# A change to a kernel

A Trainium2 kernel in raw Bass. Each change is traced through the code before it is run; then its result is given, and at the end why.

## The inputs

The reference program's inputs, by name, type and shape:

~~~text
x: float32 [8, 512, 1024]
ctx_2048: float32 [8, 512, 1024]
g_xattn: float32 [1]
g_ffn: float32 [1]
L0_xattn_time_decay: float32 [1024]
L0_xattn_time_first: float32 [1024]
L0_ffn_conv_w: float32 [1024, 2]
L0_ffn_Wq: float32 [1024, 512]
L0_ffn_Wk: float32 [1024, 512]
L0_ffn_Wv: float32 [1024, 1024]
L0_ffn_Wg: float32 [1024, 1024]
L0_ffn_router_w: float32 [16, 64, 2]
L0_ffn_Wout: float32 [1024, 1024]
~~~

## The kernel

This version passes the check below. Parts that the changes do not touch are left out, as marked.

~~~python
from contextlib import ExitStack
import concourse.bass as bass
from concourse import mybir
F32 = mybir.dt.float32
I32 = mybir.dt.int32
F16 = mybir.dt.float16
BF16 = mybir.dt.bfloat16
ALU = mybir.AluOpType
ACT = mybir.ActivationFunctionType
AX_X = mybir.AxisListType.X
P = 128
NB = 8
TT = P // NB
SEG = TT + 1
C = 1024
KC = C // P
# ... lines 17 to 19 left out
HALF = C // 2
H = 16
DK = 32
DV = 64
BLK = 32
NBLK = P // BLK
HG = 4
# ... lines 27 to 32 left out
HEAD_BOUND = float(DV) ** 0.5
# ... lines 34 to 38 left out
G_TOP = 2.0 ** 14
UNITS = ("v0", "v1", "q", "k", "g0", "g1", "o0", "o1")
UV, UQ, UK, UG, UO = 0, 2, 3, 4, 6
ROWS = (len(UNITS), 0, 1, 2, 3, len(UNITS) + 1, 4, 5, 6, 7)
def flamingo_layer(nc, x, ctxt, g_xattn, g_ffn, decay_cols, first_cols, conv_cols, w_q, w_k, w_v, w_g,
# ... lines 44 to 48 left out
    with ExitStack() as ctx:
        def sb(name, shape, dt=F32):
            return ctx.enter_context(nc.sbuf_tensor(name, shape, dt))
        def bank(name):
            return ctx.enter_context(nc.psum_tensor(name, [P, HALF], F32))
        def sem(name):
            return ctx.enter_context(nc.semaphore(name))
        NU = len(UNITS)
        UW = KC * HALF
        big = sb("big", [P, 2 * UW * NU + 4 * UW], F16)
        def hi_of(u):
            return big[:, 2 * UW * u:2 * UW * u + UW]
        def lo_of(u):
            return big[:, 2 * UW * u + UW:2 * UW * (u + 1)]
        def stage_of(u):
            return big[:, 2 * UW * u + UW:2 * UW * (u + 1) + UW].bitcast(F32)
        work = big[:, 2 * UW * NU:].bitcast(F32)
        x_ring = sb("x_ring", [P, 4, C])
# ... lines 67 to 71 left out
        fb = sb("fb", [P, C])
        h_hi = sb("h_hi", [P, C], F16)
        h_lo = sb("h_lo", [P, C], F16)
        o_sb = work[:, 0:C]
        g_split = work[:, C:2 * C].bitcast(F16)
        v = work[:, 2 * C:3 * C]
        route = work[:, 3 * C:3 * C + HALF // 2].bitcast(BF16)
# ... lines 79 to 84 stand in the diff
        k_sb = work[:, 4 * C + HALF:5 * C]
        rot_q = work[:, 5 * C:5 * C + HALF]
        rot_k = work[:, 5 * C + HALF:6 * C]
        probs, same_m = rot_q, rot_k
        sg = work[:, 6 * C:7 * C]
        gt_hi, gt_lo = g_split[:, 0:C], g_split[:, C:2 * C]
        tmp = work[:, 7 * C:8 * C]
# ... lines 92 to 104 stand in the diff
        sin2 = sb("sin2", [P, DK])
        cnt_c = sb("cnt_c", [P, 1])
        small = sb("small", [P, 378])
        at = [0]
        def col(n):
            at[0] += n
            return small[:, at[0] - n:at[0]]
# ... lines 112 to 114 left out
        mx = col(len(UNITS) + 2)
        sw = col(len(UNITS) + 2)
        inv = col(len(UNITS))
        tg = col(2)
        base = col(2)
# ... lines 120 to 131 left out
        coef = col(H)
        ctmp = col(H)
        ossq = col(H)
        ftmp = col(H)
        fac = col(H)
        gmx = col(1)
        grc = col(1)
# ... lines 139 to 154 stand in the diff
            ("max_done", "wsum_done", "bound_diag", "bound_row", "wbound_all", "wscale_done", "whi_done", "wlo_done"))
        s_router, s_base = sem("router_loaded"), sem("base_done")
# ... lines 157 to 159 left out
        s_qp, s_kp, s_vp, s_gp, s_up = sem("q_proj"), sem("k_proj"), sem("v_proj"), sem("g_proj"), sem("out_proj")
# ... lines 161 to 172 left out
        s_z, s_z2, s_pre, s_h, s_hhi, s_hlo = (sem(n) for n in
# ... lines 174 to 176 left out
        s_qt, s_kt = sem("q_transposed"), sem("k_transposed")
        s_dlp, s_dlc, s_dl = sem("logits_matmul"), sem("logits_copied"), sem("route_logits")
# ... lines 179 to 186 stand in the diff
            ("sign_part", "sign_done", "tanh_done", "prob_done", "cum_done", "coef_done"))
        s_sm = sem("dve_small")
# ... lines 189 to 192 left out
        s_tc, s_tp = sem("by_time_copied"), sem("by_time_transposed")
# ... lines 194 to 201 left out
        block = ctx.enter_context(nc.Block())
# ... lines 203 to 221 left out
        def after(eng, s, value):
            if not isinstance(value, int) or value > 0:
                eng.wait_ge(s, value)
# ... lines 225 to 248 left out
        def _(sp):
            def load_x(j, slot):
                sp.dma_start(x_ring[:, slot, :], x[:, bass.ds(j * TT, TT), :]).then_inc(s_x, 16)
            def load_v(j):
                sp.dma_start(vx[:, :], ctxt[:, bass.ds(j * TT, TT), :]).then_inc(s_vl, 16)
            def load_unit(u):
                sp.dma_start(stage_of(u).rearrange("p (k n) -> p k n", k=KC),
                             w_src[u].rearrange("(k p) n -> p k n", p=P)).then_inc(s_w[u], 16)
            load_x(0, 0)
            for dst, src in ((dk, decay_cols), (eu, first_cols), (cw0, conv_cols[0]), (cw1, conv_cols[1]),
                             (ident[:, :], identity), (tg[:, 0:1], g_xattn.to_broadcast([P, 1])),
                             (tg[:, 1:2], g_ffn.to_broadcast([P, 1]))):
                sp.dma_start(dst, src).then_inc(s_const, 16)
# ... lines 262 to 271 stand in the diff
            for u in range(2, 5):
                load_unit(u)
            sp.wait_ge(s_xnp, 2)
# ... lines 275 to 277 left out
            sp.wait_ge(s_vm, 2 * KC)
            def step(i, slot, main, nxt, nxt2, prev, prev2):
                if prev2 and not prev:
                    for g in range(2):
                        part = slice(g * HALF, (g + 1) * HALF)
# ... lines 283 to 301 left out
        def _(pe):
            def transposes(dst, src, s, order):
                for n in range(4):
                    last = nc.tensor.transpose(order(dst[:, n * P:(n + 1) * P]), src[:, n * P:(n + 1) * P], ident[:, :])
                last.then_inc(s, 1)
            def project(dst, a_hi, a_lo, u, s, part=None, before_last=None):
                chunks = range(KC) if part is None else range(part * KC // 2, (part + 1) * KC // 2)
                for kc in chunks:
                    hi, lo = (a[:, kc * P:(kc + 1) * P] for a in (a_hi, a_lo))
                    nc.tensor.matmul(dst[:, :], hi, hi_of(u)[:, kc * HALF:(kc + 1) * HALF], start=(kc == 0), stop=False)
                    nc.tensor.matmul(dst[:, :], hi, lo_of(u)[:, kc * HALF:(kc + 1) * HALF], start=False, stop=False)
                    if before_last is not None and kc == KC - 1:
                        before_last()
                    last = nc.tensor.matmul(dst[:, :], lo, hi_of(u)[:, kc * HALF:(kc + 1) * HALF], start=False, stop=(kc == KC - 1))
                if part != 0:
                    last.then_inc(s, 1)
            def unit_ready(u):
                if u in (UV, UV + 1):
                    pe.wait_ge(s_vhi, KC * (u - UV + 1))
                    pe.wait_ge(s_vlo, KC * (u - UV + 1))
                else:
                    pe.wait_ge(s_whi, 2 * (u - UQ + 1))
                    wait_lo(pe, u)
# ... lines 325 to 353 stand in the diff
                unit_ready(UQ)
                project(ps_g[0], h_hi, h_lo, UQ, s_qp, 0)
                bound_row(5)
                project(ps_g[0], h_hi, h_lo, UQ, s_qp, 1)
                unit_ready(UK)
                project(ps_g[1], h_hi, h_lo, UK, s_kp, 0)
# ... lines 360 to 365 stand in the diff
                pe.wait_ge(s_q, 1)
                project(ps_g[0], h_hi, h_lo, UV, s_vp)
                sign_sums(0)
                unit_ready(UV + 1)
                pe.wait_ge(s_k, 1)
                project(ps_g[1], h_hi, h_lo, UV + 1, s_vp)
                bound_row(7)
                unit_ready(UG)
                pe.wait_ge(s_vc, 1)
                project(ps_g[0], h_hi, h_lo, UG, s_gp)
                xn_transposes(1, True)
                unit_ready(UG + 1)
# ... lines 378 to 389 stand in the diff
                    bank_free(i, 0, prev2)
                    after(pe, s_hlo, 2 * i + 1)
# ... lines 392 to 406 stand in the diff
                    after(pe, s_sgn, i + 1)
                    after(pe, s_th, 2 * i + 1)
                    after(pe, s_vc, 2 * i + 1)
                    project(ps_g[0], h_hi, h_lo, UG, s_gp)
                if prev:
# ... lines 412 to 443 left out
            def route_products(i):
                after(pe, s_hlo, 2 * (i + 1))
                for a in (h_hi, h_lo):
                    for kc in range(KC):
                        rows = slice(kc % 4 * 2 * H, (kc % 4 + 1) * 2 * H)
                        last = nc.tensor.matmul(ps_t[1][rows, 0:P], w_route_hl[:, kc * 2 * H:(kc + 1) * 2 * H],
                                                a[:, kc * P:(kc + 1) * P], start=(a is h_hi and kc < 4),
                                                stop=(a is h_lo and kc >= 4))
                last.then_inc(s_dlp, 1)
            def route_logits(i):
# ... lines 454 to 461 stand in the diff
            def sign_sums(i):
                after(pe, s_sgn, i + 1)
                nc.tensor.matmul(ps_t[0][:, 0:H], causal_m[:, :], sgn, start=True, stop=True).then_inc(s_cump, 1)
            def xn_transposes(n, main):
                for g in range(2):
                    after(pe, s_xn, 2 * n + g + 1)
                    if main:
                        after(pe, s_sgp, n)
                        after(pe, s_th, 2 * n - 1)
                        after(pe, s_cum, n)
                    transposes(ps_t[g], vx[:, g * HALF:(g + 1) * HALF], s_xnp, by_batch)
# ... lines 473 to 476 left out
            def scores(i):
                for h in range(H):
                    tokens = slice(h * BLK, (h + 1) * BLK)
                    for n in range(NBLK):
                        dims = slice(n * BLK, (n + 1) * BLK)
                        last = nc.tensor.matmul(ps_s[0][dims, tokens], k_sb[dims, tokens], q_sb[dims, tokens],
                                                start=True, stop=True)
                last.then_inc(s_sp, 1)
            def values_ready(i, g):
                after(pe, s_p, i + 1)
                after(pe, s_vc, 2 * i + g + 1)
                after(pe, s_gtlo, 2 * (i - 1) + g + 1)
                after(pe, s_gthi, 2 * (i - 1) + g + 1)
            def values(i, g):
                for h in range(8 * g, 8 * g + 8):
                    for n in range(NBLK):
                        rows = slice(n * BLK, (n + 1) * BLK)
                        last = nc.tensor.matmul(ps_o[g][rows, (h - 8 * g) * DV:(h - 8 * g + 1) * DV],
                                                probs[rows, h * BLK:(h + 1) * BLK], v[rows, h * DV:(h + 1) * DV],
                                                start=True, stop=True)
                last.then_inc(s_op, 1)
            def bound_row(n):
                pe.wait_ge(s_diag, n + 1)
                after(pe, s_wall, n)
                nc.tensor.matmul(row_bank(n)[:, 0:P], ones, diag, start=True, stop=True).then_inc(s_row, 1)
            def rows_by_time(src, width, count):
                pe.wait_ge(s_tc, count)
                nc.tensor.transpose(ps_t[0][0:width, 0:P], src, ident[:, :]).then_inc(s_tp, 1)
                pe.wait_ge(s_tc, count + 1)
# ... lines 506 to 509 left out
            bound_row(0)
            rows_by_time(turn[:, P:P + 2 * DK + 1], 2 * DK + 1, 1)
            rows_by_time(causal_m[:, :], P, 3)
            pe.wait_ge(s_tc, 5)
# ... lines 514 to 537 stand in the diff
            A = nc.scalar.activation
# ... lines 539 to 541 left out
            A(dk, dk, ACT.Exp, scale=-1.0).then_inc(s_ca, 1)
            act.wait_ge(s_cv, 10)
            A(eu, eu, ACT.Exp).then_inc(s_ca, 1)
            A(tg[:, 0:1], tg[:, 0:1], ACT.Tanh, scale=-1.0).then_inc(s_ca, 1)
            A(tg[:, 1:2], tg[:, 1:2], ACT.Tanh).then_inc(s_ca, 1)
            A(cw_abs[:, 0:KC], cw0, ACT.Abs).then_inc(s_ca, 1)
            A(sgn[:, 0:KC], cw1, ACT.Abs).then_inc(s_ca, 1)
            def tokens_by_time():
                act.wait_ge(s_tables, 16 * 4)
                A(turn[:, P:P + DK], cos2[:, :], ACT.Copy).then_inc(s_tcc, 1)
# ... lines 552 to 558 left out
                A(cos2[:, :], ps_t[1][:, 0:DK], ACT.Copy).then_inc(s_tcc, 1)
                A(sin2[:, :], ps_t[1][:, DK:2 * DK], ACT.Copy).then_inc(s_tcc, 1)
                act.wait_ge(s_tcc, 4)
                A(cnt_c[:, :], ps_t[1][:, 2 * DK:2 * DK + 1], ACT.Copy).then_inc(s_tc, 1)
                act.wait_ge(s_tp, 3)
                A(turn[:, 0:P].rearrange("p (t b) -> p t b", b=NB), by_time(ps_t[0][:, 0:P]), ACT.Copy).then_inc(s_tc, 1)
                act.wait_ge(s_tp, 4)
                A(causal_m[:, :].rearrange("p (t b) -> p t b", b=NB), by_time(ps_t[1][:, 0:P]), ACT.Copy).then_inc(s_tc, 1)
                act.wait_ge(s_tp, 5)
                for n in range(NBLK):
                    part = slice(n * BLK, (n + 1) * BLK)
                    A(seen[part, :], ps_t[0][part, part], ACT.Copy).then_inc(s_tc, 1)
                A(to_batch.rearrange("p (b t) -> p b t", t=TT), ident[:, :].rearrange("p (t b) -> p b t", b=NB), ACT.Copy)\
# ... lines 572 to 582 stand in the diff
                if u < UG:
                    A(sink, stage_of(u), ACT.Abs, accum_out=mx[:, u:u + 1]).then_inc(s_wsum, 1)
                elif u < UO:
# ... lines 586 to 603 stand in the diff
                    act.wait_ge(s_vt, 2 * KC)
                else:
                    wait_lo(act, u - 1)
                for part in (slice(0, UW // 2), slice(UW // 2, UW)):
                    A(hi_of(u)[:, part], stage_of(u)[:, part], ACT.Copy, scale=sw[:, u:u + 1]).then_inc(s_whi, 1)
            def exp_k(j, slot):
# ... lines 610 to 613 left out
                for g in range(2):
                    part = slice(g * HALF, (g + 1) * HALF)
                    A(ek[:, part], x_ring[:, slot, part], ACT.Exp, scale=rs1, bias=nb1).then_inc(s_e, 1)
# ... lines 617 to 627 left out
            def first_step():
                act.wait_ge(s_wsum, 4)
# ... lines 630 to 633 left out
                split_unit(4)
                polynomial(1)
                route_prob(0)
                bound_unit(5)
                act.wait_ge(s_wsum, 6)
                copy_v(0, 0)
# ... lines 640 to 648 stand in the diff
                silu_h(1)
                split_h(1, 0)
                split_h(1, 1)
            def step(i, slot, main, nxt, nxt2, prev, prev2):
                n, p = i + 1, i - 1
                if prev:
                    for g in range(2):
# ... lines 656 to 666 stand in the diff
                if i == 1:
                    split_unit(7)
                if main:
                    copy_v(i, 0)
                    copy_v(i, 1)
                if nxt:
# ... lines 673 to 675 left out
                if prev:
                    for g in range(2):
                        act.wait_ge(s_gtp, 2 * p + g + 1)
                        act.wait_ge(s_ss, p + 1)
                        A(gt_hi[:, g * HALF:(g + 1) * HALF], ps_o[g][:, :], ACT.Copy).then_inc(s_gthi, 1)
# ... lines 681 to 707 left out
            def normed_x(n, slot):
                act.wait_ge(s_nb2, n + 1)
                act.wait_ge(s_evt, 2 * (n + 1))
                for g in range(2):
                    part = slice(g * HALF, (g + 1) * HALF)
                    A(vx[:, part], x_ring[:, slot, part], ACT.Identity, scale=rs2, bias=nb2).then_inc(s_xn, 1)
# ... lines 714 to 716 left out
            def split_h(n, g):
                act.wait_ge(s_h, n + 1)
                after(act, s_gp, 2 * n)
                A(h_hi[:, g * HALF:(g + 1) * HALF], fa[:, g * HALF:(g + 1) * HALF], ACT.Copy,
                  scale=sw[:, len(UNITS):len(UNITS) + 1]).then_inc(s_hhi, 1)
            def silu_gate(i, g):
# ... lines 723 to 725 left out
                A(sg[:, g * HALF:(g + 1) * HALF], ps_g[g][:, :], ACT.Silu,
                  scale=inv[:, UG + g:UG + g + 1]).then_inc(s_sg, 1)
            def copy_v(i, g):
                act.wait_ge(s_vp, 2 * i + g + 1)
                after(act, s_op, 2 * i)
                A(v[:, g * HALF:(g + 1) * HALF], ps_g[g][:, :], ACT.Copy,
                  scale=inv[:, UV + g:UV + g + 1]).then_inc(s_vc, 1)
# ... lines 733 to 777 stand in the diff
        @block.vector
        def _(dve):
            V = nc.vector
            U, R = len(UNITS), len(UNITS) + 1
            def spread(n):
                u = ROWS[n]
                if u == U:
# ... lines 785 to 795 stand in the diff
                u = ROWS[n]
                dve.wait_ge(s_row, n + 1)
                V.tensor_reduce(mx[:, u:u + 1], row_bank(n)[:, 0:P], AX_X, ALU.max).then_inc(s_wall, 1)
                dve.wait_ge(s_wall, n + 1)
                V.reciprocal(sw[:, u:u + 1], mx[:, u:u + 1]).then_inc(s_sm, 1)
                dve.wait_ge(s_sm, n + 1)
            def set_scale(n):
                scale_of(n)
                u = ROWS[n]
                V.tensor_scalar(inv[:, u:u + 1], mx[:, u:u + 1], mx[:, U:U + 1],
# ... lines 806 to 815 stand in the diff
                    after(dve, s_wlo, 2 * (u - UQ) + h)
# ... lines 817 to 830 stand in the diff
                dve.wait_ge(s_rws, 2)
                V.scalar_tensor_tensor(hl[:, :, 1, :], rows, sw[:, R:R + 1], hl[:, :, 0, :], ALU.mult, ALU.subtract)\
                 .then_inc(s_rw, 1)
            def norm_stats(j, src, st, mv, s_bn, s_ag):
                after(dve, s_ag, j)
                for g in range(2):
                    last = V.bn_stats(st[:, 6 * g:6 * g + 6], src[:, g * HALF:(g + 1) * HALF])
                last.then_inc(s_bn, 1)
# ... lines 839 to 858 left out
            def add_state(dst, done):
                rows = dst.rearrange("p (s t) -> p s t", t=TT)
                V.tensor_tensor(rows, rows, seg_rows[:, :, 0:TT], ALU.add).then_inc(done, 1)
            def step(i, slot, main, nxt, nxt2, prev, prev2):
# ... lines 863 to 867 left out
                if prev:
                    dve.wait_ge(s_sq, 2 * (p + 1))
                    V.tensor_reduce(ossq, by_head(squares, DV), AX_X, ALU.add).then_inc(s_ss, 1)
                if prev and not main:
                    for g in range(2):
                        final(i - 2, g, (slot + 2) % 4)
                    for g in range(2):
                        part = slice(g * HALF, (g + 1) * HALF)
                        after(dve, s_gtp, 2 * p)
                        V.tensor_tensor(o_sb[:, part], ps_o[g][:, :], sg[:, part], ALU.mult).then_inc(s_og, 1)
# ... lines 878 to 898 stand in the diff
                    for g in range(2):
                        dve.wait_ge(s_og, g + 1)
                        rows = by_head(o_sb[:, g * HALF:(g + 1) * HALF], DV)
                        V.tensor_tensor(rows, rows, per_head(fac, 8 * g, 8 * g + 8, DV), ALU.mult).then_inc(s_gt, 1)
                if prev and main:
                    dve.wait_ge(s_sgf, p + 1)
                    after(dve, s_gtp, 2 * p)
                    if i == 1:
                        wait_lo(dve, UO + 1)
                    for g in range(2):
                        part = slice(g * HALF, (g + 1) * HALF)
                        V.tensor_tensor(o_sb[:, part], ps_o[g][:, :], sg[:, part], ALU.mult).then_inc(s_gt, 1)
# ... lines 911 to 920 left out
                if prev:
                    for g in range(2):
                        dve.wait_ge(s_gthi, 2 * p + g + 1)
                        part = slice(g * HALF, (g + 1) * HALF)
# ... lines 925 to 946 left out
            def signs(i):
                dve.wait_ge(s_dl, i + 1)
                after(dve, s_route, i)
                after(dve, s_cump, i)
                V.tensor_scalar(sgn, ps_t[1][:, P:P + H], 0.0, 2.0, ALU.is_ge, ALU.mult).then_inc(s_sgp, 1)
                dve.wait_ge(s_sgp, i + 1)
                V.tensor_scalar(sgn, sgn, -1.0, None, ALU.add).then_inc(s_sgn, 1)
            def out_scale(p):
                dve.wait_ge(s_gmt, p + 1)
                after(dve, s_fin, 2 * p)
                V.tensor_tensor(usc, base, ps_s[1][:, H:H + 1].to_broadcast([P, 2]), ALU.mult).then_inc(s_us, 1)
# ... lines 958 to 985 left out
            def numerator_turn(n):
                dve.wait_ge(s_ev, n + 1)
                dve.wait_ge(s_den, n + 1)
                recurrence_turn(n, vx[:, :], carry_a, s_svb, s_evt)
            def numerator_terms(n):
                after(dve, s_yt, n)
                first_terms(n, s_evt, fb[:, :], s_fdb)
# ... lines 993 to 1002 left out
            def ratio_num(n):
                dve.wait_ge(s_num, n + 1)
                V.tensor_tensor(fb[:, :], fb[:, :], ek[:, :], ALU.mult).then_inc(s_nr, 1)
            def ratio_correction(n):
                dve.wait_ge(s_near, n + 1)
                dve.wait_ge(s_nr, n + 1)
                V.scalar_tensor_tensor(fb[:, :], fa[:, :], 2.0, fb[:, :], ALU.subtract, ALU.mult).then_inc(s_cor, 1)
# ... lines 1010 to 1013 left out
            def recurrence_output(n):
                dve.wait_ge(s_cor, n + 1)
                dve.wait_ge(s_poly, 2 * (n + 1))
                V.scalar_tensor_tensor(fb[:, :], ek[:, :], 0.75, fb[:, :], ALU.add, ALU.mult).then_inc(s_y, 1)
            def output_transpose(n):
                dve.wait_ge(s_y, n + 1)
                V.transpose(fa[:, :], fb[:, :]).then_inc(s_yt, 1)
            def residual(n, slot):
                xs = x_ring[:, slot, :]
                dve.wait_ge(s_yt, n + 1)
                V.scalar_tensor_tensor(xs, fa[:, :], tg[:, 0:1], xs, ALU.mult, ALU.add).then_inc(s_x2, 1)
                dve.wait_ge(s_x2, n + 1)
                norm_stats(n, xs, st2, mv2, s_bn2, s_ag2)
# ... lines 1027 to 1073 left out
            def first_norm(j, slot):
                dve.wait_ge(s_x, 16 * (j + 1))
                norm_stats(j, x_ring[:, slot, :], st1, mv1, s_bn1, s_ag1)
            def first_step():
# ... lines 1078 to 1092 left out
                set_scale(7)
# ... lines 1094 to 1096 left out
                lo_unit(5)
                first_norm(2, 2)
# ... lines 1099 to 1113 stand in the diff
            V.memset(carry_a[:, :], 0.0).then_inc(s_cv, 1)
            V.memset(carry_b[:, :], 0.0).then_inc(s_cv, 1)
            V.memset(decay[:, :], 0.0).then_inc(s_cv, 1)
# ... lines 1117 to 1128 stand in the diff
            dve.wait_ge(s_cv, 10)
            dve.wait_ge(s_ca, 7)
            V.tensor_copy(cbt(decay[:, :])[:, :, :, 1:SEG],
                          dk.rearrange("p (c o q) -> p c o q", o=1, q=1).to_broadcast([P, CB, BB, TT]))\
             .then_inc(s_cv, 1)
            V.tensor_tensor(cw_abs[:, 0:KC], cw_abs[:, 0:KC], sgn[:, 0:KC], ALU.add).then_inc(s_cv, 1)
            dve.wait_ge(s_cv, 12)
            V.tensor_reduce(mx[:, U:U + 1], cw_abs[:, 0:KC], AX_X, ALU.max).then_inc(s_max, 1)
            V.tensor_reduce(r_sum, ident[:, :].rearrange("p (j h) -> p h j", h=H), AX_X, ALU.add).then_inc(s_rw, 1)
            spread(0)
            scale_of(0)
            V.tensor_scalar(sw[:, U:U + 1], sw[:, U:U + 1], H_TOP / LN_BOUND / W_TOP, None, ALU.mult).then_inc(s_hsc, 1)
            denominator_terms(0)
            denominator_scan(0)
            numerator_turn(0)
            numerator_terms(0)
            spread(1)
            numerator_pass(0)
            set_scale(1)
# ... lines 1148 to 1190 stand in the diff
            split_route_weights(5)
            pipeline(step, first_step)
        @block.gpsimd
        def _(pool):
            G = nc.gpsimd
            def norm_scale(j, mv, ve, rs, nm, nb, shift, s_ag, s_rs, s_nb):
                pool.wait_ge(s_ag, j + 1)
                G.tensor_tensor(ve, mv[:, 1:2], eps_c[:, 0:1], ALU.add).then_inc(s_rs, 1)
                pool.wait_ge(s_rs, 3 * j + 1)
                G.tensor_tensor(rs, ve, nhalf[:, 0:1], ALU.pow).then_inc(s_rs, 1)
                pool.wait_ge(s_rs, 3 * j + 2)
                after(pool, s_nb, j)
                G.tensor_tensor(nm, mv[:, 0:1], rs, ALU.mult).then_inc(s_rs, 1)
                pool.wait_ge(s_rs, 3 * j + 3)
                G.tensor_tensor(nb, shift, nm, ALU.subtract).then_inc(s_nb, 1)
# ... lines 1206 to 1209 left out
            def exp_kv(j):
                pool.wait_ge(s_e, 2 * (j + 1))
# ... lines 1212 to 1220 stand in the diff
                pool.wait_ge(s_ss, p + 1)
                pool.wait_ge(s_cf, p + 1)
                G.tensor_tensor(ftmp, coef, coef, ALU.mult).then_inc(s_fp, 1)
                pool.wait_ge(s_fp, 6 * p + 1)
                G.tensor_tensor(ftmp, ftmp, ossq, ALU.mult).then_inc(s_fp, 1)
                pool.wait_ge(s_fp, 6 * p + 2)
                G.tensor_tensor(ftmp, ftmp, dv_c, ALU.mult).then_inc(s_fp, 1)
                pool.wait_ge(s_fp, 6 * p + 3)
                G.tensor_tensor(ftmp, ftmp, eps_c, ALU.add).then_inc(s_fp, 1)
                pool.wait_ge(s_fp, 6 * p + 4)
                G.tensor_tensor(fac, ftmp, nhalf, ALU.pow).then_inc(s_fp, 1)
                pool.wait_ge(s_fp, 6 * p + 5)
                G.tensor_tensor(fac, fac, coef, ALU.mult).then_inc(s_fp, 1)
# ... lines 1234 to 1236 left out
            def step(i, slot, main, nxt, nxt2, prev, prev2):
# ... lines 1238 to 1245 left out
                if main:
# ... lines 1247 to 1251 left out
                    G.tensor_tensor(by_head(route, BLK), per_head(sgn, 0, H, BLK),
                                    seen.rearrange("p (o l) -> p o l", o=1).to_broadcast([P, H, BLK]), ALU.mult)\
                     .then_inc(s_route, 1)
                if nxt:
                    second_scale(n)
                if nxt2:
                    first_scale(i + 2)
                    pool.wait_ge(s_fda, i + 3)
# ... lines 1260 to 1267 stand in the diff
            pool.wait_ge(s_tc, 10)
            pipeline(step, lambda: step(0, 0, True, True, True, False, False))
_INPUTS = ("x", "ctx_2048", "g_xattn", "g_ffn", "decay", "first", "conv", "wq", "wk", "wv", "wg", "router", "wout",
# ... lines 1271 to 1311 left out
~~~

## The check

Each version is built for the chip and then run in the instruction-level simulator with its race detector on. The run must end, and the outputs must be finite and agree with the reference within bounds. A version can fail by a data race, a semaphore race, a deadlock, NaN or inf, wrong values, a read of memory that it has not written, or a refusal by the build. The simulator fills memory that was never written with NaN and refuses most reads of bytes that still belong to an earlier tile. The race detector takes semaphore waits and drains, with what follows from them, as order. Queue order serves between TensorE's matmuls and transposes, except in the row-tile case below; on another engine it does not order a compute instruction's write after an earlier compute instruction's read, whatever the distance. It also counts as data races, when nothing orders them, two engines on one PSUM bank and 32-partition quadrant, reads included; two matmuls from different row tiles of one tiling mode into one bank and quadrant; and two Pool instructions in which different Q7 cores both read or both write the same 16 partitions, the cores being counted from each operand's start partition. A wait on an engine's compute instruction covers its earlier compute instructions. Most reads of SBUF or PSUM bytes last written under another tensor's name are refused, padding included.

## Change 1, to the kernel above

~~~diff
--- before.py
+++ after.py
@@ -79,6 +79,7 @@
         seen = work[:, 3 * C + HALF // 2 + P // 2:3 * C + HALF // 2 + P // 2 + BLK]
         turn = work[:, 3 * C + HALF:4 * C]
         to_batch = turn[:, 0:P]
+        w_route = turn[:, P:2 * P]
         w_route_hl = turn[:, 2 * P:3 * P].bitcast(F16)
         logits_t = turn[:, 3 * P:4 * P]
         q_sb = work[:, 4 * C:4 * C + HALF]
@@ -92,13 +93,14 @@
         squares = tmp
         sgn_t = tmp[:, 0:HALF // 2].bitcast(BF16)
         turned = (x_ring[:, 2, 0:HALF], x_ring[:, 2, HALF:C])
-        centring = x_ring[:, 3, 0:P]
-        ones, diag = x_ring[:, 3, P:2 * P], x_ring[:, 3, 2 * P:3 * P]
-        routers = x_ring[:, 3, 3 * P:3 * P + 4 * HG]
+        BW = P + 2
+        blocks = [t[:, 0:4 * BW].rearrange("p (b n) -> p b n", b=4) for t in (tmp, v)]
+        less_mean = x_ring[:, 3, 2 * P:3 * P]
+        ones, diag = x_ring[:, 3, 0:P], x_ring[:, 3, P:2 * P]
         router_rows = [x_ring[0:2 * HG, 3, (4 + n) * P:(5 + n) * P] for n in range(3)]
         sink = work[:, 4 * C:6 * C].bitcast(BF16)
         late_sink = work[:, 0:8 * C].rearrange("p (o n) -> p o n", o=2)[:, :, 2 * C:3 * C].bitcast(BF16)
-        half_sink = sg.bitcast(BF16)
+        last_sink = x_ring[:, 3, HALF:C].bitcast(BF16)
         ident = sb("ident", [P, P])
         causal_m = sb("causal_m", [P, P])
         cos2 = sb("cos2", [P, DK])
@@ -139,16 +141,19 @@
         gsc = col(1)
         usc = col(2)
         r_inv = col(1)
-        mx2 = col(2)
+        mx4 = col(8)
         r_sum = col(H)
         seed_b, minus_one, half_c = col(1), col(1), col(1)
         carry_b = sb("carry_b", [P, CB * BB])
         carry_a = sb("carry_a", [P, CB * BB])
         ps_t = (bank("ps_t0"), bank("ps_t1"))
-        ps_g = (bank("ps_g0"), bank("ps_g1"))
+        ps_gg = ctx.enter_context(nc.psum_tensor("ps_g", [P, 2 * HALF], F32))
+        ps_g = (ps_gg[:, 0:HALF], ps_gg[:, HALF:2 * HALF])
         ps_s = (bank("ps_s0"), bank("ps_s1"))
-        ps_o = (bank("ps_o0"), bank("ps_o1"))
-        ps_v = (ps_g[0], ps_g[1], ps_t[0], ps_t[1])
+        ps_oo = ctx.enter_context(nc.psum_tensor("ps_o", [P, 2 * HALF], F32))
+        ps_o = (ps_oo[:, 0:HALF], ps_oo[:, HALF:2 * HALF])
+        ps_v = [pair[:, :].rearrange("p (b n) -> p b n", b=4) for pair in (ps_gg, ps_oo)]
+        ps_turn = ps_s[1]
         s_const, s_w = sem("const_loaded"), [sem(f"weight_loaded{n}") for n in range(NU)]
         s_x, s_vl, s_store = sem("x_loaded"), sem("v_loaded"), sem("out_stored")
         s_max, s_wsum, s_diag, s_row, s_wall, s_wsc, s_whi, s_wlo = (sem(n) for n in
@@ -179,8 +184,9 @@
         s_rw, s_rws = sem("route_weights"), sem("route_weights_scaled")
         s_vt, s_vtc, s_vm, s_vhi, s_vlo = (sem(n) for n in
             ("v_weights_turned", "v_weights_copied", "v_weights_centred", "v_hi_done", "v_lo_done"))
+        s_vr = sem("route_sums_copied")
         s_tables, s_hsc = sem("tables_loaded"), sem("h_scale")
-        s_whalf, s_mx2 = sem("half_sum_done"), sem("half_sums_added")
+        s_wpart, s_mx4 = sem("part_sum_done"), sem("part_sums_added")
         s_cm, s_cen, s_rd, s_rdt, s_rtab = (sem(n) for n in
             ("centring_parts", "centring_done", "router_diff", "router_turned", "routers_done"))
         s_sgp, s_sgn, s_th, s_pr, s_cum, s_cf = (sem(n) for n in
@@ -262,10 +268,10 @@
             for dst, src in ((causal_m[:, :], causal), (cos2[:, :], cos_rows), (sin2[:, :], sin_rows),
                              (cnt_c[:, :], count_rows)):
                 sp.dma_start(dst, src).then_inc(s_tables, 16)
+            for n in range(2):
+                sp.dma_start(router_rows[n], router[n:n + 1, :].rearrange("o (m n) -> (o m) n", n=P)).then_inc(s_router, 16)
             load_v(0)
             load_unit(0)
-            for n in range(2):
-                sp.dma_start(router_rows[n], router[n:n + 1, :].rearrange("o (m n) -> (o m) n", n=P)).then_inc(s_router, 16)
             load_unit(1)
             sp.wait_ge(s_x, 16)
             load_x(1, 1)
@@ -325,29 +331,20 @@
             def turn_block(m):
                 u, kc = UV + m // KC, m % KC
                 pe.wait_ge(s_w[u], 16)
-                after(pe, s_vtc, m - 1)
+                after(pe, s_vtc, m)
                 for n in range(4):
-                    last = nc.tensor.transpose(ps_o[m % 2][:, n * P:(n + 1) * P],
+                    last = nc.tensor.transpose(ps_turn[:, n * P:(n + 1) * P],
                                                stage_of(u)[:, kc * HALF + n * P:kc * HALF + (n + 1) * P], ident[:, :])
                 last.then_inc(s_vt, 1)
             def centre_block(m):
-                u, kc = m // KC, m % KC
                 pe.wait_ge(s_vtc, m + 1)
                 if m == 0:
-                    pe.wait_ge(s_cen, 1)
-                    pe.wait_ge(s_rtab, 2)
-                    pe.wait_ge(s_tc, 10)
-                after(pe, s_vhi, m - 3)
-                after(pe, s_vlo, m - 3)
-                if m in (KC + 2, KC + 3):
-                    pe.wait_ge(s_z, m - KC - 1)
-                    pe.wait_ge(s_z2, m - KC - 1)
+                    pe.wait_ge(s_cen, 2)
+                    pe.wait_ge(s_rtab, 4)
+                after(pe, s_vlo, m - 1)
                 for n in range(4):
-                    block = turned[m % 2][:, n * P:(n + 1) * P]
-                    nc.tensor.matmul(ps_v[m % 4][:, n * P:(n + 1) * P], block, centring, start=True, stop=True)
-                    pair = 4 * u + n
-                    last = nc.tensor.matmul(ps_s[1][:, kc * H + 2 * pair:kc * H + 2 * pair + 2], block,
-                                            routers[:, 2 * pair:2 * pair + 2], start=True, stop=True)
+                    last = nc.tensor.matmul(ps_v[m % 2][:, n, 0:BW], turned[m % 2][:, n * P:(n + 1) * P],
+                                            blocks[m // KC][:, n, :], start=True, stop=True)
                 last.then_inc(s_vm, 1)
             def first_step():
                 bound_row(4)
@@ -360,6 +357,7 @@
                 bound_row(6)
                 project(ps_g[1], h_hi, h_lo, UK, s_kp, 1)
                 pe.wait_ge(s_rw, 4)
+                pe.wait_ge(s_tc, 10)
                 route_products(0)
                 route_logits(0)
                 unit_ready(UV)
@@ -378,12 +376,9 @@
                 pe.wait_ge(s_vc, 2)
                 project(ps_g[1], h_hi, h_lo, UG + 1, s_gp, None, lambda: scores_ready(0))
                 scores(0)
-                bound_row(8)
-                values_ready(0, 0)
-                values(0, 0)
-                bound_row(9)
-                values_ready(0, 1)
-                values(0, 1)
+                for g in range(2):
+                    values_ready(0, g)
+                    values(0, g)
             def step(i, slot, main, nxt, nxt2, prev, prev2):
                 n, p = i + 1, i - 1
                 if main:
@@ -392,15 +387,24 @@
                     project(ps_g[0], h_hi, h_lo, UQ, s_qp, 0)
                     after(pe, s_hlo, 2 * (i + 1))
                     project(ps_g[0], h_hi, h_lo, UQ, s_qp, 1)
-                if prev:
+                if prev and i > 1:
                     gate_max_turn(p)
                 if main:
                     route_products(i)
                     bank_free(i, 1, prev2)
-                    project(ps_g[1], h_hi, h_lo, UK, s_kp)
+                    project(ps_g[1], h_hi, h_lo, UK, s_kp, 0)
+                    if i == 1:
+                        bound_row(8)
+                    project(ps_g[1], h_hi, h_lo, UK, s_kp, 1)
                     route_logits(i)
                     after(pe, s_q, i + 1)
-                    project(ps_g[0], h_hi, h_lo, UV, s_vp)
+                    project(ps_g[0], h_hi, h_lo, UV, s_vp, 0)
+                    if i == 1:
+                        bound_row(9)
+                    project(ps_g[0], h_hi, h_lo, UV, s_vp, 1)
+                    if i == 1:
+                        pe.wait_ge(s_wall, 10)
+                        gate_max_turn(0)
                     sign_sums(i)
                     after(pe, s_k, i + 1)
                     project(ps_g[1], h_hi, h_lo, UV + 1, s_vp)
@@ -454,8 +458,6 @@
                 after(pe, s_dlc, i + 1)
                 nc.tensor.matmul(ps_t[1][:, P:P + H], logits_t, r_sum, start=True, stop=True).then_inc(s_dl, 1)
             def gate_max_turn(p):
-                if p == 0:
-                    pe.wait_ge(s_wall, 10)
                 after(pe, s_gm2, p + 1)
                 after(pe, s_us, p)
                 nc.tensor.matmul(ps_s[1][:, H:H + 1], to_batch, gmx, start=True, stop=True).then_inc(s_gmt, 1)
@@ -514,24 +516,19 @@
             nc.tensor.transpose(ps_t[0][:, 0:P], causal_m[:, :], ident[:, :]).then_inc(s_tp, 1)
             pe.wait_ge(s_rd, 1)
             nc.tensor.transpose(ps_t[1][:, 0:2 * HG], router_rows[2], ident[0:2 * HG, 0:2 * HG]).then_inc(s_rdt, 1)
-            turn_block(0)
-            turn_block(1)
-            bound_row(1)
-            for m in range(KC):
-                centre_block(m)
-                turn_block(m + 2)
-            bound_row(2)
-            for n in (KC - 2, KC - 1):
-                pe.wait_ge(s_vlo, n + 1)
-            xn_transposes(0, False)
-            for m in range(KC, KC + 5):
-                centre_block(m)
-                turn_block(m + 2)
-            bound_row(3)
-            centre_block(KC + 5)
-            turn_block(KC + 7)
-            centre_block(KC + 6)
-            centre_block(KC + 7)
+            for m in range(2 * KC):
+                turn_block(m)
+                if m == 2:
+                    bound_row(1)
+                if m == 6:
+                    bound_row(2)
+                if m == 9:
+                    xn_transposes(0, False)
+                if m == 14:
+                    bound_row(3)
+                if m:
+                    centre_block(m - 1)
+            centre_block(2 * KC - 1)
             pipeline(step, first_step)
         @block.scalar
         def _(act):
@@ -572,11 +569,11 @@
                  .then_inc(s_tc, 1)
             def routers_by_dim():
                 act.wait_ge(s_rdt, 1)
-                act.wait_ge(s_cm, 4)
-                pairs = routers.rearrange("p (m s) -> p m s", s=2)
-                for k in range(2):
-                    part = slice(k * DV, (k + 1) * DV)
-                    A(pairs[part, :, k], ps_t[1][part, 0:2 * HG], ACT.Copy).then_inc(s_rtab, 1)
+                act.wait_ge(s_cm, 5)
+                for u in range(2):
+                    for k in range(2):
+                        part = slice(k * DV, (k + 1) * DV)
+                        A(blocks[u][part, :, P + k], ps_t[1][part, HG * u:HG * (u + 1)], ACT.Copy).then_inc(s_rtab, 1)
             def bound_unit(u):
                 act.wait_ge(s_w[u], 16)
                 after(act, s_wsum, u)
@@ -586,18 +583,23 @@
                     A(late_sink, stage_of(u).rearrange("p (o n) -> p o n", o=2), ACT.Abs, accum_out=mx[:, u:u + 1])\
                      .then_inc(s_wsum, 1)
                 else:
-                    A(half_sink, stage_of(u)[:, 0:UW // 2], ACT.Abs, accum_out=mx[:, u:u + 1]).then_inc(s_whalf, 1)
-                    act.wait_ge(s_whalf, u - UO + 1)
-                    A(half_sink, stage_of(u)[:, UW // 2:UW], ACT.Abs, accum_out=mx2[:, u - UO:u - UO + 1]).then_inc(s_wsum, 1)
+                    for c in range(4):
+                        part = slice(c * C, (c + 1) * C)
+                        n = 4 * (u - UO) + c
+                        after(act, s_wpart, n)
+                        A(last_sink, stage_of(u)[:, part], ACT.Abs, accum_out=mx4[:, n:n + 1]).then_inc(s_wpart, 1)
             def copy_turned(m):
                 act.wait_ge(s_vt, m + 1)
                 after(act, s_vm, m - 1)
-                A(turned[m % 2], ps_o[m % 2][:, :], ACT.Copy).then_inc(s_vtc, 1)
+                A(turned[m % 2], ps_turn[:, :], ACT.Copy).then_inc(s_vtc, 1)
             def split_centred(m):
                 u, kc = UV + m // KC, m % KC
                 act.wait_ge(s_vm, m + 1)
                 act.wait_ge(s_wsc, u + 1)
-                A(hi_of(u)[:, kc * HALF:(kc + 1) * HALF], ps_v[m % 4][:, :], ACT.Copy, scale=sw[:, u:u + 1]).then_inc(s_vhi, 1)
+                A(hi_of(u)[:, kc * HALF:(kc + 1) * HALF].rearrange("p (b n) -> p b n", b=4),
+                  ps_v[m % 2][:, :, 0:P], ACT.Copy, scale=sw[:, u:u + 1]).then_inc(s_vhi, 1)
+                A(w_route[:, kc * H + 8 * u:kc * H + 8 * u + 8].rearrange("p (b s) -> p b s", b=4),
+                  ps_v[m % 2][:, :, P:BW], ACT.Copy).then_inc(s_vr, 1)
             def split_unit(u):
                 act.wait_ge(s_wsc, u + 1)
                 if u == UQ:
@@ -640,9 +642,6 @@
                 copy_v(0, 1)
                 split_unit(5)
                 normed_x(1, 1)
-                bound_unit(6)
-                bound_unit(7)
-                act.wait_ge(s_wsum, NU)
                 silu_gate(0, 0)
                 silu_gate(0, 1)
                 exp_k(2, 2)
@@ -656,11 +655,17 @@
                         after(act, s_op, 2 * p + g + 1)
                         A(squares[:, g * HALF:(g + 1) * HALF], ps_o[g][:, :], ACT.Square).then_inc(s_sq, 1)
                 if i == 1:
-                    split_unit(6)
+                    bound_unit(6)
                 if main:
                     copy_q(i)
+                if i == 1:
+                    bound_unit(7)
+                if main:
                     copy_logits(i)
                     copy_k(i)
+                if i == 1:
+                    split_unit(6)
+                if main:
                     route_prob(i)
                 if nxt:
                     seed(n)
@@ -733,45 +738,51 @@
             exp_k(0, 0)
             tokens_by_time()
             routers_by_dim()
-            bound_unit(0)
             copy_turned(0)
             copy_turned(1)
+            bound_unit(0)
+            copy_turned(2)
             act.wait_ge(s_seed_c, 3)
             seed(0)
-            for m in range(4):
-                split_centred(m)
-                copy_turned(m + 2)
+            split_centred(0)
+            copy_turned(3)
+            split_centred(1)
             polynomial(0)
-            for m in (4, 5):
-                split_centred(m)
-                copy_turned(m + 2)
+            copy_turned(4)
+            split_centred(2)
+            copy_turned(5)
+            split_centred(3)
+            bound_unit(1)
+            copy_turned(6)
+            split_centred(4)
+            copy_turned(7)
+            split_centred(5)
+            copy_turned(8)
             split_centred(6)
+            normed_x(0, 0)
+            copy_turned(9)
             split_centred(7)
-            bound_unit(1)
-            normed_x(0, 0)
-            copy_turned(8)
-            copy_turned(9)
             exp_k(1, 1)
+            copy_turned(10)
             split_centred(8)
+            copy_turned(11)
             split_centred(9)
             silu_h(0)
             split_h(0, 0)
             split_h(0, 1)
-            copy_turned(10)
-            copy_turned(11)
+            copy_turned(12)
             split_centred(10)
+            copy_turned(13)
             split_centred(11)
             bound_unit(2)
-            copy_turned(12)
-            copy_turned(13)
+            copy_turned(14)
             split_centred(12)
+            copy_turned(15)
             split_centred(13)
-            split_unit(2)
             bound_unit(3)
-            copy_turned(14)
-            copy_turned(15)
             split_centred(14)
             split_centred(15)
+            split_unit(2)
             seed(1)
             split_unit(3)
             pipeline(step, first_step)
@@ -785,11 +796,12 @@
                     dve.wait_ge(s_max, 1)
                 elif u == R:
                     dve.wait_ge(s_rw, 2)
+                elif u < UO:
+                    dve.wait_ge(s_wsum, u + 1)
                 else:
-                    dve.wait_ge(s_wsum, u + 1)
-                if u in (UO, UO + 1):
-                    V.tensor_tensor(mx[:, u:u + 1], mx[:, u:u + 1], mx2[:, u - UO:u - UO + 1], ALU.add).then_inc(s_mx2, 1)
-                    dve.wait_ge(s_mx2, u - UO + 1)
+                    dve.wait_ge(s_wpart, 4 * (u - UO + 1))
+                    V.tensor_reduce(mx[:, u:u + 1], mx4[:, 4 * (u - UO):4 * (u - UO + 1)], AX_X, ALU.add).then_inc(s_mx4, 1)
+                    dve.wait_ge(s_mx4, u - UO + 1)
                 after(dve, s_row, n)
                 V.tensor_scalar(diag, ident[:, :], mx[:, u:u + 1], TINY, ALU.mult, ALU.max).then_inc(s_diag, 1)
             def scale_of(n):
@@ -806,10 +818,11 @@
                                 LN_BOUND * W_TOP / H_TOP, ALU.mult, ALU.mult).then_inc(s_wsc, 1)
             def lo_block(m):
                 u, kc = UV + m // KC, m % KC
-                part = slice(kc * HALF, (kc + 1) * HALF)
-                dve.wait_ge(s_vhi, m + 1)
-                V.scalar_tensor_tensor(lo_of(u)[:, part], ps_v[m % 4][:, :], sw[:, u:u + 1], hi_of(u)[:, part],
-                                       ALU.mult, ALU.subtract).then_inc(s_vlo, 1)
+                lo, hi = (a[:, kc * HALF:(kc + 1) * HALF].rearrange("p (b n) -> p b n", b=4)
+                          for a in (lo_of(u), hi_of(u)))
+                dve.wait_ge(s_vr, m + 1)
+                V.scalar_tensor_tensor(lo, ps_v[m % 2][:, :, 0:P], sw[:, u:u + 1], hi, ALU.mult, ALU.subtract)\
+                 .then_inc(s_vlo, 1)
             def lo_unit(u):
                 for h, part in enumerate((slice(0, UW // 2), slice(UW // 2, UW))):
                     dve.wait_ge(s_whi, 2 * (u - UQ) + h + 1)
@@ -817,14 +830,14 @@
                     V.scalar_tensor_tensor(lo_of(u)[:, part], stage_of(u)[:, part], sw[:, u:u + 1], hi_of(u)[:, part],
                                            ALU.mult, ALU.subtract).then_inc(s_wlo, 1)
             def route_bound():
-                dve.wait_ge(s_vm, 2 * KC)
-                V.tensor_reduce(mx[:, R:R + 1], ps_s[1][:, 0:KC * H], AX_X, ALU.max, apply_absolute_value=True).then_inc(s_rw, 1)
+                dve.wait_ge(s_vr, 2 * KC)
+                V.tensor_reduce(mx[:, R:R + 1], w_route, AX_X, ALU.max, apply_absolute_value=True).then_inc(s_rw, 1)
             def split_route_weights(n):
                 scale_of(n)
                 V.tensor_scalar(r_inv, mx[:, R:R + 1], mx[:, U:U + 1], LN_BOUND * W_TOP / H_TOP, ALU.mult, ALU.mult)\
                  .then_inc(s_rw, 1)
                 hl = w_route_hl.rearrange("p (k s h) -> p k s h", s=2, h=H)
-                rows = ps_s[1][:, 0:KC * H].rearrange("p (k h) -> p k h", h=H)
+                rows = w_route.rearrange("p (k h) -> p k h", h=H)
                 V.tensor_scalar(hl[:, :, 0, :], rows, sw[:, R:R + 1], None, ALU.mult).then_inc(s_rws, 1)
                 dve.wait_ge(s_rw, 3)
                 V.tensor_scalar(r_sum, r_sum, r_inv, None, ALU.mult).then_inc(s_rws, 1)
@@ -878,21 +891,32 @@
                 if nxt:
                     denominator_scan(n)
                     numerator_turn(n)
-                if prev:
+                if prev and i > 1:
                     out_scale(p)
                 if main:
                     rotate_q(i)
                 if i == 1:
+                    spread(8)
+                if nxt:
+                    numerator_terms(n)
+                if main:
+                    signs(i)
+                if i == 1:
+                    set_scale(8)
+                    spread(9)
+                if i == 1:
+                    set_scale(9)
+                    for g in range(2):
+                        V.tensor_scalar(base[:, g:g + 1], mx[:, UO + g:UO + g + 1], tg[:, 1:2], HEAD_BOUND / G_TOP,
+                                        ALU.mult, ALU.mult).then_inc(s_base, 1)
                     lo_unit(6)
                 if nxt:
-                    numerator_terms(n)
-                if main:
-                    signs(i)
-                if nxt:
                     numerator_scan(n)
-                if main:
-                    if i == 1:
-                        lo_unit(7)
+                if i == 1:
+                    lo_unit(7)
+                    dve.wait_ge(s_base, 2)
+                    out_scale(0)
+                if main:
                     route_coefficients(i)
                 if prev and not main:
                     dve.wait_ge(s_f, p + 1)
@@ -1099,15 +1123,8 @@
                 conv_products(1, 0)
                 conv_products(1, 1)
                 conv_sum(1)
-                spread(8)
                 mask(0)
-                set_scale(8)
-                spread(9)
                 gate_scale(0)
-                set_scale(9)
-                for g in range(2):
-                    V.tensor_scalar(base[:, g:g + 1], mx[:, UO + g:UO + g + 1], tg[:, 1:2], HEAD_BOUND / G_TOP,
-                                    ALU.mult, ALU.mult).then_inc(s_base, 1)
                 h_low(1)
             for cols, value in ((nhalf, -0.5), (eps_c, EPS), (dv_c, 1.0 / DV), (shift1, -SHIFT), (shift2, 0.0)):
                 V.memset(cols, value).then_inc(s_cv, 1)
@@ -1117,12 +1134,13 @@
             for cols, value in ((seed_b, SEED_BIAS), (minus_one, -1.0), (half_c, 0.5)):
                 V.memset(cols, value).then_inc(s_seed_c, 1)
             V.memset(ones, 1.0 / W_TOP).then_inc(s_cv, 1)
-            V.memset(centring, 0.0).then_inc(s_cm, 1)
-            V.memset(routers, 0.0).then_inc(s_cm, 1)
-            dve.wait_ge(s_cm, 2)
+            V.memset(less_mean, 0.0).then_inc(s_cm, 1)
+            for u in range(2):
+                V.memset(blocks[u][:, :, P:BW], 0.0).then_inc(s_cm, 1)
+            dve.wait_ge(s_cm, 3)
             for k in range(2):
                 part = slice(k * DV, (k + 1) * DV)
-                V.memset(centring[part, part], -1.0 / DV).then_inc(s_cm, 1)
+                V.memset(less_mean[part, part], -1.0 / DV).then_inc(s_cm, 1)
             first_norm(0, 0)
             dve.wait_ge(s_const, 16 * 7)
             V.tensor_scalar(eu, eu, U_MAX, None, ALU.min).then_inc(s_cv, 1)
@@ -1148,43 +1166,43 @@
             numerator_add(0)
             lo_block(0)
             ratio_den(0)
+            ratio_num(0)
             lo_block(1)
-            ratio_num(0)
+            ratio_correction(0)
             lo_block(2)
-            ratio_correction(0)
+            recurrence_output(0)
+            output_transpose(0)
             lo_block(3)
-            recurrence_output(0)
+            residual(0, 0)
             lo_block(4)
-            output_transpose(0)
+            spread(2)
+            first_norm(1, 1)
             lo_block(5)
-            residual(0, 0)
+            set_scale(2)
             lo_block(6)
             lo_block(7)
-            first_norm(1, 1)
-            spread(2)
             conv_products(0, 0)
-            set_scale(2)
             conv_products(0, 1)
             conv_sum(0)
             lo_block(8)
             lo_block(9)
             dve.wait_ge(s_hsc, 1)
             h_low(0)
+            lo_block(10)
             denominator_terms(1)
-            lo_block(10)
             lo_block(11)
             denominator_scan(1)
             spread(3)
             lo_block(12)
             set_scale(3)
+            numerator_turn(1)
             lo_block(13)
-            numerator_turn(1)
-            lo_unit(2)
             spread(4)
             numerator_terms(1)
-            set_scale(4)
             lo_block(14)
             lo_block(15)
+            lo_unit(2)
+            set_scale(4)
             route_bound()
             spread(5)
             lo_unit(3)
@@ -1212,9 +1230,12 @@
                 pool.wait_ge(s_vl, 16 * (j + 1))
                 G.tensor_tensor(vx[:, :], vx[:, :], ek[:, :], ALU.mult).then_inc(s_ev, 1)
             def tables():
-                pool.wait_ge(s_cm, 4)
+                pool.wait_ge(s_cm, 5)
                 pool.wait_ge(s_const, 16 * 7)
-                G.tensor_tensor(centring, centring, ident[:, :], ALU.add).then_inc(s_cen, 1)
+                for u in range(2):
+                    G.tensor_tensor(blocks[u][:, :, 0:P], less_mean.rearrange("p (o n) -> p o n", o=1).to_broadcast([P, 4, P]),
+                                    ident[:, :].rearrange("p (o n) -> p o n", o=1).to_broadcast([P, 4, P]), ALU.add)\
+                     .then_inc(s_cen, 1)
                 pool.wait_ge(s_router, 16 * 2)
                 G.tensor_tensor(router_rows[2], router_rows[0], router_rows[1], ALU.subtract).then_inc(s_rd, 1)
             def head_factors(p):
@@ -1260,8 +1281,8 @@
                     exp_kv(i + 2)
             pool.wait_ge(s_cv, 9)
             first_scale(0)
+            tables()
             exp_kv(0)
-            tables()
             second_scale(0)
             first_scale(1)
             exp_kv(1)
~~~

### Trace

1. Hunks in order.
 - `w_route = turn[:, P:2 * P]` is a new name in `turn`.
 - `blocks` in `tmp` and `v`, `less_mean`, moved `ones`/`diag`, and `last_sink` in x_ring slot 3 replace `centring`, `routers`, `half_sink`.
 - `mx2 = col(2)` becomes `mx4 = col(8)`. `ps_gg` and `ps_oo` are two-bank tensors, `ps_v` is two pairs, and `ps_turn` is `ps_s[1]`.
 - New semaphores are `s_vr`, `s_wpart`, `s_mx4`; `s_whalf` and `s_mx2` go.
 - SP issues the router loads earlier.
 - PE: `turn_block`, `centre_block` and the prologue loop change. `bound_row(8)` and `bound_row(9)` move from `first_step` to step 1, and so does the `s_wall` wait of `gate_max_turn(0)`.
 - ACT: `routers_by_dim`, `bound_unit`, `copy_turned`, `split_centred` change; `bound_unit(6)` and `(7)` move to step 1.
 - DVE: `spread`, `lo_block`, the route bound and split change; rows 8 and 9, `base` and `out_scale(0)` move to step 1; the memsets change.
 - Pool: `tables()` builds both blocks and runs before `exp_kv(0)`.

2. PSUM shapes. `ps_v` views 1024 fp32 as [P, 4, 256]. Blocks n=0,1 lie in the first bank and n=2,3 in the second; each output is 130 columns, from 0 or 256 of a bank, so none crosses a bank. Every matmul is a complete group with `start=True`. The Trainium skill's PSUM page says that this clears bits and not data, so n=1 leaves the result of n=0 alone. Banks: 2 + 2 + 2 + 2 = 8, which fits.

3. Do the route sums keep their place? Formerly the column was `kc * H + 2 * pair` with pair = 4u+n. Now the base is `kc * H + 8 * u` with (b s), giving 8u + 2n + s, which is equal. The largest index is 7·16+8+8 = 128, the width of `w_route`. `blocks[u][part, :, P + k]` takes 4 router columns from `HG * u`, which matches. The other halves of these columns come from the zero memset, counted by `s_cm`: 1 + 2 + 2 = 5, and both readers wait for 5.

4. Are `turned` and `ps_turn` safe? Turn m waits `s_vtc` >= m, so the copy of m-1 has read the bank. Copy m waits `s_vm` >= m-1, so centre m-2 has read `turned[m % 2]`. Centre m waits `s_vlo` >= m-1, so lo m-2 is done with the pair; lo waits `s_vr`, after both ACT reads. Trips: centre 0 waits for nothing on `s_vlo`, centre 2 needs 1, centre 15 needs 14. ACT and DVE do not meet on a pair.

5. Does the prologue stall? At m=2 `bound_row(1)` needs `spread(1)`, fed by `bound_unit(0)`, issued after copy 1. Turn 1 precedes, so it proceeds. At m=6 `bound_row(2)` needs `spread(2)`, behind lo 4. Split 4 needs centre 4 (trip m=5), and copy 6 needs turn 6, issued before the row. `bound_unit(1)` precedes copy 6, so that closes. At m=9 `xn_transposes(0, False)` needs `normed_x(0, 0)`, behind split 6 and copy 8, both ready. At m=14 `bound_row(3)` needs `spread(3)`, behind lo 11; copy 13 and split 11 need turn 13 and centre 11, both earlier. The last trips need `s_vlo` 13 and 14, supplied by lo 12 and lo 13. No cycle shows.

6. The `s_tc` 10 wait left centre 0. Could `xn_transposes` overwrite `ps_t[0]` before ACT's `seen` copies? PE waits `s_rtab` 4, and `routers_by_dim` follows `tokens_by_time` on ACT; a wait on ACT covers its earlier instructions. The removed `s_z` and `s_z2` waits guarded PSUM that the blocks no longer use. `route_products(0)` waits `s_hlo` 2, produced behind the DVE convolution; its exact reads of `ps_t` are left out.

7. Step 1 on ACT, `bound_unit(6)`. It waits `s_w[6]` 16, then `after(act, s_wsum, u)` with u=6. Increments of `s_wsum` are one for each of units 0 to 3 in the `u < UG` branch and one for each of units 4 and 5 in the `elif u < UO` branch: total 6. This passes. Four chunks of 1024 elements fill `last_sink`, 512 fp32 seen as 1024 BF16. They wait `s_wpart` 0, 1, 2, 3 and leave it at 4. The sink rewrites are ordered.

8. `bound_unit(7)` next. The unchanged opening runs `after(act, s_wsum, u)` with u=7. What raised `s_wsum` from 6 to 7? Formerly the last line of the `else` branch, `A(half_sink, ...).then_inc(s_wsum, 1)` for unit 6. That line is removed, and the new branch ends every activation with `.then_inc(s_wpart, 1)`. The semaphore stays at 6 while ACT waits for 7.

9. Can something else supply the seventh increment? Waits removed with the old block are `act.wait_ge(s_wsum, NU)` in `first_step` and the DVE wait for units 6 and 7. `spread` keeps `dve.wait_ge(s_wsum, u + 1)` for u < UO, and `first_step` keeps waits for 4 and 6. Those fit exactly one increment per unit, which leaves no room for an unseen source. The wait is therefore unmeetable on every schedule.

10. What stops with it? ACT never reaches `copy_logits(1)`. PE stops in `route_logits(1)` on `s_dlc` 2. DVE can do `spread(8)` from `s_wpart` 4, then `signs(1)` waits `s_dl` 2 for ever. The rest of step 1 hangs.

11. Remaining places. Had `s_wsum` reached 7, `spread(9)` would wait `s_wpart` 8, which unit 7 gives; `set_scale(8)` would precede `split_unit(6)`, and `out_scale(0)` would follow `gate_max_turn(0)`. That order is acyclic. SP's load of x_ring slot 3, which must follow the last use of `ones`, `diag` and `last_sink`, is left out. `small` stays 378 columns while the `col` total grows by 6; several allocations are left out, so its slack cannot be formed.

12. Weighing. The certain fault is the wait for `s_wsum` 7 against a total of 6, met on ACT in step 1 on every schedule. The `small` width, which would stop the build, and the slot 3 load are only possibilities behind unseen lines. The forecast is a hang.

Verdict before the run: it deadlocks (chance of passing: 3 in 100).

### Result

The version deadlocked.

~~~text
DeadlockException: Deadlock detected!
simulate(): machine quiescent with 33 timeline(s) still parked — deadlock:
  core 0 I-13451: parked on SemWait { wait: SyncWait { sync_type: semaphore, id: 113, ant_name: Some("wsum_done"), wait_mode: sem_ge_imm, wait_value: Some(7), wait_reg: None }, receive_overhead_ns: 4 }
  core 0 I-15810: parked on SemWait { wait: SyncWait { sync_type: semaphore, id: 181, ant_name: Some("route_logits"), wait_mode: sem_ge_imm, wait_value: Some(2), wait_reg: None }, receive_overhead_ns: 11 }
  core 0 I-20183: parked on SemWait { wait: SyncWait { sync_type: semaphore, id: 171, ant_name: Some("k_copied"), wait_mode: sem_ge_imm, wait_value: Some(2), wait_reg: None }, receive_overhead_ns: 8 }
  core 0 I-86: parked on SemWait { wait: SyncWait { sync_type: semaphore, id: 117, ant_name: Some("wscale_done"), wait_mode: sem_ge_imm, wait_value: Some(8), wait_reg: None }, receive_overhead_ns: 0 }
  core 0 I-943: parked on SemWait { wait: SyncWait { sync_type: semaphore, id: 180, ant_name: Some("logits_copied"), wait_mode: sem_ge_imm, wait_value: Some(2), wait_reg: None }, receive_overhead_ns: 29 }
[cut]
~~~

## Trying a fix

Step 8 found it: `wsum_done` parked at 7 is `after(act, s_wsum, u)` in `bound_unit(7)`, against a total of 6. A repair must cap that wait at `UO`; units 6 and 7 already order `last_sink` through `s_wpart`, so no further increment is needed.

~~~diff
--- before.py
+++ after.py
@@ -577,5 +577,5 @@
             def bound_unit(u):
                 act.wait_ge(s_w[u], 16)
-                after(act, s_wsum, u)
+                after(act, s_wsum, min(u, UO))
                 if u < UG:
                     A(sink, stage_of(u), ACT.Abs, accum_out=mx[:, u:u + 1]).then_inc(s_wsum, 1)
~~~

For units 6 and 7 the wait becomes 6, which units 0 to 5 supply; unit 7's first chunk still waits for `s_wpart` 4. ACT can then reach `copy_logits(1)` and release `route_logits(1)`, and `set_scale(9)` gives `s_wsc` 8. The printed order of step 1 looks acyclic. The risk is what the hang hid: the bank that `row_bank` gives rows 8 and 9, and the slot 3 load, both in left-out lines. A pass is likely. Chance of passing: 82 in 100.

The patched version passed the check.

The pass confirms that step 1 now completes and that `s_wpart` suffices to order the reuse of `last_sink`; the patched version was not run on a chip. The patch cures the fault and gives up no part of the change. "must cap that wait at `UO`" is too strong: making that wait only for units below `UO` is another way to mend it, since ACT already waits for `s_wsum` 6 in `first_step`; no run tested this.

## Why change 1 failed

The deciding rule is arithmetic in the code: no wait for at least a count may exceed the sum of its increments. Before the change each unit raised `s_wsum` once, unit 6 by its second `half_sink` activation, so the index `u` in `bound_unit` was always a count that could be met. The Trainium skill's page on debugging hangs lists an unsatisfiable semaphore wait as a cause of hangs, so a chip would hang too (not run).

The trace in hindsight. The forecast was right, by the right cause. Step 8 decided it, after step 7 counted the total of 6; step 10 predicted the parked waits on `s_dlc` 2 and `s_dl` 2, and the message shows both.

Two steps hold a false statement. Step 1 says that `out_scale(0)` and the `s_wall` wait of `gate_max_turn(0)` move to step 1. Both were there before, under `if prev:` with p = 0; the change only puts them later within step 1. Nothing in the forecast rests on this. Step 3: "The largest index is 7·16+8+8 = 128". The sum is the exclusive end of the last slice; the largest index is 127. The fit in `w_route` stands.

Step 9 inferred from the visible waits that no unseen line raises `s_wsum` to 7. Its "leaves no room for an unseen source" is too strong, since waits for at least a count put no ceiling on the increments; the message bears out the conclusion. Steps 6 and 11 left doubts on unseen lines: the `ps_t` reads, the slack in `small` after 6 more columns, and the slot 3 load. The patched version has these unchanged and passes, so the check finds no fault there.

To carry over. When a branch's increments move to a new semaphore, recount every wait on the old one, including a wait computed from an index and shared by all branches of a helper, against the increments that remain.
